# A change to a kernel

A Trainium2 kernel in Tile for eight cores. Each change is traced through the code before it is run; then its result is given, and at the end why.

## The inputs

From the reference program:

~~~python
kernel_name = 'mk_seq_preln_d1_jaxref_r8_008e20'
~~~

The reference program's inputs, by name, type and shape, before any split over the cores:

~~~text
L0_attn_x: bfloat16 [32, 256, 128]
L0_attn_W_in: bfloat16 [512, 128]
L0_attn_conv_w: bfloat16 [256, 1, 4]
L0_attn_conv_b: bfloat16 [256]
L0_attn_W_gate: bfloat16 [96, 256]
L0_attn_W_delta: bfloat16 [256, 64]
L0_attn_delta_bias: bfloat16 [256]
L0_attn_A_log: bfloat16 [256, 16]
L0_attn_D: bfloat16 [256]
L0_attn_W_out: bfloat16 [128, 256]
L0_ffn_gate_w: bfloat16 [8, 128]
L0_ffn_w_gate: bfloat16 [8, 128, 176]
L0_ffn_w_up: bfloat16 [8, 128, 176]
L0_ffn_w_down: bfloat16 [8, 176, 128]
L0_ffn_sw_gate: bfloat16 [128, 352]
L0_ffn_sw_up: bfloat16 [128, 352]
L0_ffn_sw_down: bfloat16 [352, 128]
~~~

## The kernel

This version passes the check below. Parts that the changes do not touch are left out, as marked.

~~~python
import numpy as np
import ml_dtypes
import concourse.bass as bass
from concourse import mybir
from concourse.kernels.custom_comms.mesh import tile_mesh_allgather_device
ALU = mybir.AluOpType
AF = mybir.ActivationFunctionType
BF = mybir.dt.bfloat16
F32 = mybir.dt.float32
AX = mybir.AxisListType.X
CORES = ("core_a", "core_b", "hbm")
GROUPS = [list(range(8))]
H2 = 2
NG = 2
S = 16
E = 8
FE = 176
NF = E * FE
NSH = 352
def input_shard_spec():
    return {"L0_attn_x": (CORES, None, None)}
def kernel(tc, ins, outs):
    nc = tc.nc
    out = outs[0][:, :, :]
    V, G, A, PE, SP = nc.vector, nc.gpsimd, nc.scalar, nc.tensor, nc.sync
    I = {k[3:]: v[(slice(None),) * len(v.shape)] for k, v in ins.items()}
# ... lines 27 to 29 left out
    cst[:, 128:] = np.tile(np.eye(64), (2, 1))
    cst_d = nc.inline_tensor(cst.astype(ml_dtypes.bfloat16), name="cst")
    with (
        tc.tile_pool(name="w", bufs=1) as wp,
        tc.tile_pool(name="act", bufs=1) as ap,
        tc.tile_pool(name="rot", bufs=2) as rp,
        tc.tile_pool(name="dr", bufs=1, space=bass.MemoryType.DRAM) as dp,
        tc.tile_pool(name="psx", bufs=2, space=bass.MemoryType.PSUM) as px,
        tc.tile_pool(name="psm", bufs=3, space=bass.MemoryType.PSUM) as pm,
        tc.tile_pool(name="psy", bufs=1, space=bass.MemoryType.PSUM) as py,
    ):
        def mm_bank(name, dt=F32, cols=512):
            return pm.tile([128, cols], dt, name=name, tag="mm")
        xt = [wp.tile([128, 4, 128], BF, name=f"x{g}") for g in range(NG)]
        xgd = x_d.rearrange("n (t b) d -> (n t) (b d)", b=4)
        cs = wp.tile([128, 192], BF, name="cs")
        ident = cs[:, :128]
        win = wp.tile([128, 4, 128], BF, name="win")
        cw = wp.tile([128, 2, 4], BF, name="cw")
        wg_ = wp.tile([96, 256], BF, name="wgate")
        wd_ = wp.tile([128, 2, 64], BF, name="wdelta")
        cols = wp.tile([128, 3, 2], BF, name="cols")
        alog = wp.tile([128, 2, S], BF, name="alog")
        wo_ = wp.tile([128, 256], BF, name="wout")
        gw_ = wp.tile([8, 128], BF, name="gw")
        SP.dma_start(out=xt[0][:].rearrange("p b d -> p (b d)"), in_=xgd[:128])
        A.dma_start(out=cs[:], in_=cst_d[:, :])
        SP.dma_start(out=win[:], in_=I["attn_W_in"].rearrange("(a p) d -> p a d", p=128))
        A.dma_start(out=cw[:], in_=I["attn_conv_w"].rearrange("(a p) o k -> p a (o k)", p=128))
        SP.dma_start(out=alog[:], in_=I["attn_A_log"].rearrange("(a p) s -> p a s", p=128))
        SP.dma_start(out=xt[1][:].rearrange("p b d -> p (b d)"), in_=xgd[128:])
        SP.dma_start(out=wg_[:], in_=I["attn_W_gate"])
        SP.dma_start(out=wd_[:], in_=I["attn_W_delta"].rearrange("(a p) r -> p a r", p=128))
        SP.dma_start(out=gw_[:], in_=I["ffn_gate_w"])
        SP.dma_start(out=wo_[:], in_=I["attn_W_out"])
        for i, nm_ in enumerate(("attn_conv_b", "attn_delta_bias", "attn_D")):
            G.dma_start(out=cols[:, i], in_=I[nm_].rearrange("(a p) -> p a", p=128))
        xr = wp.tile([128, 4, 2, 128], BF, name="xr")
        wg = wp.tile([128, 14 * 128], BF, name="wg")
        wu = wp.tile([128, 14 * 128], BF, name="wu")
        wdn = wp.tile([128, 14, 128], BF, name="wdn")
# ... lines 71 to 89 left out
        xnT = [ap.tile([128, 2, 259], BF, name=f"xnT{g}") for g in range(NG)]
        u = [ap.tile([128, 2, 2, 256], BF, name=f"u{g}") for g in range(NG)]
        so = [ap.tile([128, 2, 2, 256], BF, name=f"so{g}") for g in range(NG)]
        dl = [ap.tile([128, 2, 2, 256], BF, name=f"dl{g}") for g in range(NG)]
        du = [ap.tile([128, 2, 2, 256], BF, name=f"du{g}") for g in range(NG)]
        duT = [ap.tile([128, 4, 2, 128], BF, name=f"duT{g}") for g in range(NG)]
        dgb = [ap.tile([128, 4, S, 64], BF, name=f"dgb{g}") for g in range(NG)]
        cbc = [ap.tile([128, 2, S, 256], BF, name=f"cbc{g}") for g in range(NG)]
        yg = [ap.tile([128, 2, 256], BF, name=f"yg{n}") for n in range(4)]
        NFB = 20
        fb = [ap.tile([128, 2, 2, 256], BF, name=f"fb{i}") for i in range(NFB)]
        bT = [ap.tile([128, 4, S], BF, name=f"bT{g}") for g in range(NG)]
        npow = wp.tile([128, 4], F32, name="npow")
        colf = wp.tile([128, 3, 2], F32, name="colf")
        wint = wp.tile([128, 4, 256], BF, name="wint")
        wot = wp.tile([128, 2, 128], BF, name="wot")
        wbc = wp.tile([128, 2, 32], BF, name="wbc")
        wz = wp.tile([128, 2, 256], BF, name="wz")
        nega = wp.tile([128, 2, S], F32, name="nega")
        ddiag = wp.tile([128, 2, 128], BF, name="ddiag")
        def ln_stats(src, nb):
            st = rp.tile([128, nb, 6], F32, name="st")
            mv = rp.tile([128, nb, 2], F32, name="mv")
            for b in range(nb):
                V.bn_stats(out=st[:, b, :], in_=src[:, b, :])
            for b in range(nb):
                V.bn_aggr(out=mv[:, b, :], in_=st[:, b, :])
            ve = rp.tile([128, nb], F32, name="ve")
            V.tensor_scalar(out=ve[:], in0=mv[:, :, 1], scalar1=1e-5, scalar2=None, op0=ALU.add)
            rs = rp.tile([128, nb], F32, name="rs")
            G.tensor_tensor(out=rs[:], in0=ve[:], in1=npow[:, :nb], op=ALU.pow)
            return mv, rs
        def normalise(dst, src, mv, rs, nb, eng):
            if eng is A:
                nm = rp.tile([128, nb], F32, name="nm")
                V.scalar_tensor_tensor(out=nm[:], in0=mv[:, :, 0], scalar=-1.0, in1=rs[:], op0=ALU.mult, op1=ALU.mult)
            for b in range(nb):
                if eng is A:
                    A.activation(dst[:, b, :], src[:, b, :], AF.Identity, scale=rs[:, b:b + 1], bias=nm[:, b:b + 1])
                else:
                    V.tensor_scalar(out=dst[:, b, :], in0=src[:, b, :], scalar1=mv[:, b, 0:1], scalar2=rs[:, b:b + 1],
                                    op0=ALU.subtract, op1=ALU.mult)
        wout = wp.tile([128, 2, 128], BF, name="woutT")
        gwc = wp.tile([128, 2, 8], BF, name="gwc")
        wog = wp.tile([128, 2, 2, 8], BF, name="wog")
        xrT = wp.tile([128, 4, 2, 128], BF, name="xrT")
# ... lines 136 to 145 left out
        wuz = wp.tile([128, nsplit, 128], BF, name="wuz")
        gh = wp.tile([8, 2, 128], BF, name="gh")
        def prep_router_rows():
            gs = wp.tile([8, 1], F32, name="gs")
            V.tensor_reduce(out=gs[:], in_=gw_[:], axis=AX, op=ALU.add)
            V.tensor_scalar(out=gs[:], in0=gs[:], scalar1=1.0 / 128, scalar2=None, op0=ALU.mult)
            gf = wp.tile([8, 128], F32, name="gf")
            V.tensor_scalar(out=gf[:], in0=gw_[:], scalar1=gs[:], scalar2=None, op0=ALU.subtract)
            V.tensor_copy(out=gh[:, 0, :], in_=gf[:])
            V.tensor_tensor(out=gh[:, 1, :], in0=gf[:], in1=gh[:, 0, :], op=ALU.subtract)
        def prep_router_T():
            pt = bank("pd", "pt1", BF)
            for i in range(2):
                PE.transpose(pt[:, 256 + 8 * i:264 + 8 * i], gh[:, i, :], ident[:8, :8])
            for a in range(2):
                PE.transpose(pt[:, a * 128:(a + 1) * 128], wo_[:, a * 128:(a + 1) * 128], ident)
            return pt
        def prep_router_evac(pt):
            V.tensor_copy(out=gwc[:], in_=pt[:, 256:272].rearrange("p (i e) -> p i e", i=2))
            V.tensor_copy(out=wout[:], in_=pt[:, :256].rearrange("p (a h) -> p a h", a=2))
        def prep_router():
            prep_router_rows()
            yield
            ptr = prep_router_T()
            yield
            prep_router_evac(ptr)
        def prep_late():
# ... lines 173 to 181 left out
            for n in range(4):
# ... lines 183 to 186 left out
                yield
        def spread_b(eng, g, s0, s1, bs=range(4)):
            n = s1 - s0
            for b in bs:
                eng.tensor_tensor(out=dgb[g][:, b, s0:s1],
                                  in0=cs[:, 128:].unsqueeze(1).broadcast_to([128, n, 64]),
                                  in1=bT[g][:, b, s0:s1].unsqueeze(2).broadcast_to([128, n, 64]), op=ALU.mult)
        def quarter(t, b):
            return t.rearrange("p q (t b) -> p b (q t)", b=4)[:, b, :]
        zero = wp.tile([128, 512], BF, name="zero")
        def bank(tag, name, dt=F32):
            pool, bufs = {"mm": (pm, 3), "x": (px, 2), "y": (py, 2), "pd": (py, 1)}[tag]
            return pool.tile([128, 512 if dt is F32 else 1024], dt, name=name, tag=tag, bufs=bufs)
        def input_stage():
# ... lines 201 to 203 left out
            def warm(n):
                for _ in range(n):
                    PE.matmul(wps[:], zero[:, :128], zero[:], start=True, stop=True)
# ... lines 207 to 215 left out
            dmy = rp.tile([128, 1], F32, name="dmy")
            A.activation(dmy[:], zero[:, 0:1], AF.Silu)
            cwf = rp.tile([128, 2, 4], F32, name="cwf")
            dg = []
            for a in range(2):
                d_ = rp.tile([128, 4, 128], BF, name="dgk")
                dg.append(d_)
            def wint_diag(a):
                for k in range(4):
                    V.tensor_scalar(out=dg[a][:, k, :], in0=ident, scalar1=cwf[:, a, k:k + 1], scalar2=None, op0=ALU.mult)
            def wint_mm(a):
                ps = bank("mm", "ps_wint")
                PE.matmul(ps[:], win[:, a, :], dg[a][:].rearrange("p k h -> p (k h)"), start=True, stop=True)
                return ps[:].rearrange("p (k h) -> p k h", k=4)
            tp = bank("y", "tpx", BF)
            def to_hidden(g, xn):
                o = tp[:, 512 * g:512 * g + 512]
                for b in range(4):
                    PE.transpose(o[:, b * 128:(b + 1) * 128], xn[:, b, :], ident)
                (A.copy if g == 0 else V.tensor_copy)(xnT[g][:, :, 3:].rearrange("p q (t b) -> p q b t", b=4),
                                                      o.rearrange("p (b q t) -> p q b t", b=4, q=2))
# ... lines 237 to 247 left out
            xn0 = rp.tile([128, 4, 128], BF, name="xn", bufs=1)
# ... lines 249 to 257 left out
            wdt = wp.tile([64, 256], BF, name="wdt")
# ... lines 259 to 273 left out
            xn1 = rp.tile([128, 4, 128], BF, name="xn", bufs=1)
# ... lines 275 to 292 left out
        def conv(g, a, tag):
            pu = bank(tag, "pu")
            for k in range(4):
                PE.matmul(pu[:], wint[:, k, a * 128:(a + 1) * 128], xnT[g][:, :, k:k + 256],
                          start=(k == 0), stop=(k == 3))
            pus[g, a] = pu
        def conv_act(g, a):
            A.activation(u[g][:, a].rearrange("p q t -> p (q t)"), pus.pop((g, a))[:], AF.Silu, bias=colf[:, 0, a:a + 1])
        pzs = {}
        def delta(g, tag, ms=(0, 1)):
            for m in ms:
                pz = bank(tag, "pz")
                for a in range(2):
                    PE.matmul(pz[:], wz[:, a, m * 128:(m + 1) * 128], u[g][:, a].rearrange("p q t -> p (q t)"),
                              start=(a == 0), stop=(a == 1))
                pzs[g, m] = pz
        def delta_u(g, m):
            V.tensor_tensor(out=du[g][:, m], in0=dl[g][:, m], in1=u[g][:, m], op=ALU.mult)
        def softplus(g, ms=(0, 1)):
            for m in ms:
                A.activation(dl[g][:, m].rearrange("p q t -> p (q t)"), pzs[g, m][:], AF.Softplus, bias=colf[:, 1, m:m + 1])
        def bc_mm(g):
            pc = bank("mm", "pc")
            for a in range(2):
                PE.matmul(pc[:S, :], wbc[:, a, 16:32], u[g][:, a].rearrange("p q t -> p (q t)"), start=(a == 0), stop=(a == 1))
            pb = bank("mm", "pb")
            for b in range(4):
                for a in range(2):
                    PE.matmul(pb[:, b * S:(b + 1) * S], quarter(u[g][:, a], b), wbc[:, a, :16],
                              start=(a == 0), stop=(a == 1))
            return pb, pc
        def bc_evac(g, pb, pc):
            csb = rp.tile([S, 2, 256], BF, name="csb")
            V.tensor_copy(out=csb[:], in_=pc[:S, :].rearrange("p (q t) -> p q t", q=2))
            V.tensor_copy(out=bT[g][:], in_=pb[:, :64].rearrange("p (b s) -> p b s", b=4))
            cdr = dp.tile([2, S, 256], BF, name=f"cdr{g}")
            SP.dma_start(out=cdr[:, :, :].rearrange("q s t -> s q t"), in_=csb[:])
            for i in range(4):
                for q in range(2):
                    SP.dma_start(out=cbc[g][:, q, 4 * i:4 * i + 4],
                                 in_=cdr[q, 4 * i:4 * i + 4].unsqueeze(0).broadcast_to([128, 4, 256]))
        def outgate(g, tags=("mm", "mm")):
            for a in range(2):
                po = bank(tags[a], "po")
                PE.matmul(po[:], wot[:, a, :], xnT[g][:, :, 3:], start=True, stop=True)
                A.activation(so[g][:, a].rearrange("p q t -> p (q t)"), po[:], AF.Silu)
        tds = {}
        def transpose_du(g, a, tag, evac=True):
            td = bank(tag, "td", BF)
            for b in range(4):
                PE.transpose(td[:, b * 128:(b + 1) * 128], quarter(du[g][:, a], b), ident)
            tds[g, a] = td
            if evac:
                transpose_evac(g, a)
        def transpose_evac(g, a):
            td = tds.pop((g, a))
            V.tensor_copy(out=duT[g][:, :, a, :], in_=td[:, :512].rearrange("p (b h) -> p b h", b=4))
        def first_group():
            conv(1, 1, "mm")
            spread_b(V, 0, 2, 4)
            yield
            delta_u(0, 1)
            yield
            transpose_du(0, 1, "pd")
            yield
            for s0 in (10, 12, 14):
                spread_b(G, 0, s0, s0 + 2)
                yield
                yield
            yield from prep_router()
        def second_group():
            conv_act(1, 0)
            conv_act(1, 1)
            outgate(0, ("mm", "pd"))
            yield
            yield
            yield
            pb, pc = bc_mm(1)
            yield
            bc_evac(1, pb, pc)
            delta(1, "mm", (0,))
            yield
            delta(1, "mm", (1,))
            softplus(1)
            hold[0] = False
            yield
            todo = [(V, s0, b0) for s0 in (0, 2) for b0 in (0, 2)] + [(G, s0, b0) for s0 in range(4, 16, 2) for b0 in (0, 2)]
            def piece(i):
                e, s0, b0 = todo[i]
                spread_b(e, 1, s0, s0 + 2, (b0, b0 + 1))
            for i in (4, 5, 6):
                piece(i)
                yield
            for m in range(2):
                delta_u(1, m)
            piece(7)
            yield
            for a in range(2):
                transpose_du(1, a, "mm")
                piece(8 + a)
                yield
            late = prep_late()
            for i in (0, 1, 2, 3, 10, 11, 12, 13, 14, 15):
                piece(i)
                next(late, None)
                yield
            for _ in late:
                yield
        hold = [False]
        fs = {}
        def exps(g):
            for a in range(2):
                for sp in range(8):
                    i = a * 8 + sp
                    f = fb[(16 * g + i) % NFB]
                    for s in range(2):
                        A.activation(f[:, :, s, 1:], dl[g][:, a, :, 1:], AF.Exp,
                                     scale=nega[:, a, 2 * sp + s:2 * sp + s + 1])
                        fs[g, a, sp] = f
                        yield
        chunks = [(n, a, sp) for a in range(2) for sp in range(8) for n in range(2)]
        chunks += [(n, a, sp) for n in (2, 3) for a in range(2) for sp in range(8)]
        K = len(chunks)
        xbs, chs, yps = {}, {}, {}
        def emit_x(k):
            n, a, sp = chunks[k]
            g, q = divmod(n, 2)
            xb = px.tile([128, 2, 256], F32, name="xb", tag="x")
            for b in range(4):
                PE.matmul(xb[:].rearrange("p s (t b) -> p s b t", b=4)[:, :, b, :], duT[g][64 * q:64 * q + 64, b, a, :],
                          dgb[g][64 * q:64 * q + 64, b, 2 * sp:2 * sp + 2, :], start=True, stop=True)
            xbs[k] = xb
        def emit_scan(k):
            n, a, sp = chunks[k]
            g, q = divmod(n, 2)
            hs = rp.tile([128, 2, 256], BF, name="hs", bufs=5)
            V.tensor_tensor_scan(out=hs[:].rearrange("p s t -> p (s t)"),
                                 data0=fs[g, a, sp][:, q].rearrange("p s t -> p (s t)"),
                                 data1=xbs.pop(k)[:].rearrange("p s t -> p (s t)"),
                                 initial=0.0, op0=ALU.mult, op1=ALU.add)
            ch = rp.tile([128, 2, 256], BF, name="ch", bufs=5)
            (V if k >= K - 2 or (k < 32 and k % 5 == 2) else G).tensor_tensor(out=ch[:], in0=hs[:], in1=cbc[g][:, q, 2 * sp:2 * sp + 2], op=ALU.mult)
            chs[k] = ch
        def emit_y(k):
            n, a, sp = chunks[k]
            g, q = divmod(n, 2)
            if sp == 0:
                yps[n, a] = py.tile([128, 256], F32, name="yp", tag="y", bufs=2)
                PE.matmul(yps[n, a][:], ddiag[:, a, :], u[g][:, a, q, :], start=True, stop=False)
            ch = chs.pop(k)
            for s in range(2):
                PE.matmul(yps[n, a][:], ident, ch[:, s, :], start=False, stop=(sp == 7 and s == 1))
        def emit_yg(k):
            n, a, sp = chunks[k]
            if sp == 7:
                g, q = divmod(n, 2)
                V.tensor_tensor(out=yg[n][:, a], in0=yps.pop((n, a))[:], in1=so[g][:, a, q], op=ALU.mult)
        def stage_c(n, fast):
            ygc = yg[n][:].rearrange("p a (t c) -> p a c t", c=2)
            def project(dst, close, part=(0, 1, 2)):
                for i in part:
                    for c in range(2):
                        if i == 0:
                            PE.matmul(dst[:, c, :], ident, xr[:, n, c, :], start=(c == 0), stop=False)
                        else:
                            PE.matmul(dst[:, c, :], ygc[:, i - 1, c, :], wout[:, i - 1, :], start=False,
                                      stop=(close and c == 1 and i == 2))
            def logits(dst, part=(0, 1, 2)):
                for k in part:
                    for c in range(2):
                        for i in range(2):
                            lhs, rhs = (xrT[:, n, c, :], gwc[:, i, :]) if k == 0 else (ygc[:, k - 1, c, :], wog[:, k - 1, i, :])
                            PE.matmul(dst[:, c * 8:c * 8 + 8], lhs, rhs, start=(k == 0 and c == 0 and i == 0),
                                      stop=(k == 2 and c == 1 and i == 1))
            pp = mm_bank("p1")
            p1 = pp[:, :256].rearrange("p (b d) -> p b d", b=2)
            pl = mm_bank("pl")[:, :16]
            if fast:
                project(p1, True, (0, 1))
                logits(pl, (0, 1))
                yield
                project(p1, True, (2,))
                logits(pl, (2,))
            else:
                project(p1, True)
                logits(pl)
            plv = pl.rearrange("p (b e) -> p b e", b=2)
            if fast:
                x1, lr = p1, plv
            else:
                x1 = rp.tile([128, 2, 128], F32, name="x1")
                lr = rp.tile([128, 2, 8], F32, name="lr")
                A.copy(x1[:], p1)
                A.copy(lr[:], plv)
                yield
            yield
            mv, rs = ln_stats(x1, 2)
            mx = rp.tile([128, 2, 8], F32, name="mx")
            for b in range(2):
                V.max(out=mx[:, b, :], in_=lr[:, b, :])
            mk = rp.tile([128, 2, 8], F32, name="mk")
            V.tensor_tensor(out=mk[:], in0=lr[:], in1=mx[:, :, 1:2].broadcast_to([128, 2, 8]), op=ALU.is_ge)
            yield
            if n < 2:
                yield
            if n == 0:
                outgate(1)
            ls = rp.tile([128, 2, 8], F32, name="ls")
            for b in range(2):
                V.tensor_scalar(out=ls[:, b, :], in0=lr[:, b, :], scalar1=mx[:, b, 0:1], scalar2=rs[:, b:b + 1],
                                op0=ALU.subtract, op1=ALU.mult)
            th = rp.tile([128, 2, 8], F32, name="th")
            A.activation(th[:], ls[:], AF.Tanh, scale=0.5)
            xn = rp.tile([128, 2, 128], BF, name="xn2")
            normalise(xn, x1, mv, rs, 2, V if fast else A)
            yield
            tp = mm_bank("tp2", BF, 1024)
            for b in range(2):
                PE.transpose(tp[:, b * 128:(b + 1) * 128], xn[:, b, :], ident)
            xT = rp.tile([128, 256], BF, name="xT")
            if not fast:
                A.copy(xT[:], tp[:, :256])
            om = rp.tile([128, 2, 8], F32, name="om")
            V.tensor_scalar(out=om[:], in0=th[:], scalar1=-1.0, scalar2=1.0, op0=ALU.mult, op1=ALU.add)
            V.reciprocal(out=om[:], in_=om[:])
            if fast:
                V.tensor_copy(out=xT[:], in_=tp[:, :256])
            ee = rp.tile([128, 2, 2, 8], F32, name="ee")
            V.scalar_tensor_tensor(out=ee[:, 1], in0=om[:], scalar=-0.5, in1=mk[:], op0=ALU.add, op1=ALU.mult)
            V.tensor_scalar(out=ee[:, 0], in0=om[:], scalar1=-0.5, scalar2=None, op0=ALU.add)
            if not fast:
                yield
            zz = rp.tile([128, 2, 2], F32, name="zz")
            V.tensor_reduce(out=zz[:], in_=ee[:], axis=AX, op=ALU.add)
            den = rp.tile([128, 2], F32, name="den")
            V.scalar_tensor_tensor(out=den[:], in0=zz[:, 0, :], scalar=1e-20, in1=zz[:, 1, :], op0=ALU.mult, op1=ALU.add)
            rd = rp.tile([128, 2], F32, name="rd")
            V.reciprocal(out=rd[:], in_=den[:])
            cm = rp.tile([128, 2, 8], BF, name="cm")
            V.scalar_tensor_tensor(out=cm[:], in0=ee[:, 1], scalar=2.5, in1=rd[:].unsqueeze(2).broadcast_to([128, 2, 8]),
                                   op0=ALU.mult, op1=ALU.mult)
            yield
            sgs, ups = {}, {}
            xc = rp.tile([128, 8, 256], BF, name="xc", bufs=2)
            hT = rp.tile([128, 14, 256], BF, name="hT")
            pds = []
            def start_down():
                pds.append(bank("pd", "pd")[:, :256].rearrange("p (c d) -> p c d", c=2))
                project(pds[0], False)
            def gate(jp):
                pg = mm_bank("pg")
                for i in range(2):
                    j = 2 * jp + i
                    PE.matmul(pg[:, i * 256:(i + 1) * 256], wg[:, j * 128:(j + 1) * 128], xT[:], start=True, stop=True)
                sg = rp.tile([128, 512], BF, name="sg", bufs=7)
                A.activation(sg[:], pg[:], AF.Silu)
                sgs[jp] = sg
            def up(jp, evac, tag="mm"):
                pu = bank(tag, "pup")
                for i in range(2):
                    j = 2 * jp + i
                    o = pu[:, i * 256:(i + 1) * 256]
                    if j >= 11:
                        PE.matmul(o, wu[:, j * 128:(j + 1) * 128], xT[:], start=True, stop=True)
                    else:
                        for z_, (e, z) in enumerate(segs[j]):
                            w = wu[:, j * 128:(j + 1) * 128] if z is None else wuz[:, z, :]
                            PE.matmul(o, w, xc[:, e, :], start=(z_ == 0), stop=(z_ == len(segs[j]) - 1))
                if evac:
                    us = rp.tile([128, 512], BF, name="us", bufs=3)
                    A.copy(us[:], pu[:])
                    pu = us
                ups[jp] = pu
            def glu(jp):
                V.tensor_tensor(out=hT[:, 2 * jp:2 * jp + 2, :].rearrange("p j t -> p (j t)"), in0=sgs.pop(jp)[:], in1=ups.pop(jp)[:], op=ALU.mult)
            def down(c, jps):
                for jp in jps:
                    for j in (2 * jp, 2 * jp + 1):
                        PE.matmul(pds[0][:, c, :], hT[:, j, c * 128:(c + 1) * 128], wdn[:, j, :], start=False,
                                  stop=(j == 11 and c == 1))
            if fast:
                gate(6)
                gate(0)
                up(6, False, "x")
                start_down()
                glu(6)
                def comb(e, tag):
                    pcb = bank(tag, "pcb")
                    for i in range(2):
                        for c in range(2):
                            PE.matmul(pcb[:, (2 * i + c) * 128:(2 * i + c + 1) * 128],
                                      cm[:, c, e + i:e + i + 1].broadcast_to([128, 128]), ident, start=True, stop=True)
                    V.tensor_tensor(out=xc[:, e:e + 2, :], in0=xT[:].unsqueeze(1).broadcast_to([128, 2, 256]),
                                    in1=pcb[:].rearrange("p (e t) -> p e t", e=2), op=ALU.mult)
                def down2(jp):
                    for c in range(2):
                        down(c, (jp,))
                comb(0, "x")
                comb(2, "y")
                gate(1)
                up(0, False, "x")
                glu(0)
                comb(4, "y")
                gate(2)
                up(1, False, "y")
                glu(1)
                comb(6, "x")
                gate(3)
                up(2, False, "y")
                glu(2)
                gate(4)
                down2(6)
                up(3, True, "x")
                gate(5)
                up(4, False, "x")
                up(5, True, "y")
                glu(4)
                glu(3)
                glu(5)
                for jp in (0, 1, 2, 4, 3, 5):
                    down2(jp)
            else:
                tcm = mm_bank("tcm", BF, 1024)
                for c in range(2):
                    PE.transpose(tcm[:8, c * 128:(c + 1) * 128], cm[:, c, :], ident)
                cmT = rp.tile([8, 256], BF, name="cmT")
                A.copy(cmT[:], tcm[:8, :256])
                cmd = dp.tile([8, 256], BF, name=f"cmd{n}")
                SP.dma_start(out=cmd[:], in_=cmT[:])
                cmb = rp.tile([128, 8, 256], BF, name="cmb", bufs=1)
                SP.dma_start(out=cmb[:], in_=cmd[:, :].unsqueeze(0).broadcast_to([128, 8, 256]))
                gate(6)
                gate(0)
                yield
                up(6, True)
                gate(1)
                yield
                glu(6)
                gate(2)
                yield
                yield
                gate(3)
                for e in (3, 4, 5, 6, 7):
                    G.tensor_tensor(out=xc[:, e:e + 1], in0=xT[:].unsqueeze(1), in1=cmb[:, e:e + 1], op=ALU.mult)
                for e0, e1 in ((0, 3),):
                    V.tensor_tensor(out=xc[:, e0:e1], in0=xT[:].unsqueeze(1).broadcast_to([128, e1 - e0, 256]),
                                    in1=cmb[:, e0:e1], op=ALU.mult)
                yield
                up(0, True)
                up(1, True)
                gate(4)
                yield
                for jp in (2, 4):
                    up(jp, True)
                    up(jp + 1, True)
                    glu(jp - 2)
                    glu(jp - 1)
                    if jp == 2:
                        gate(5)
                    yield
                start_down()
                glu(4)
                glu(5)
                for c in range(2):
                    down(c, (6, 0))
                yield
                for c in range(2):
                    down(c, (1, 2, 3))
                yield
                for c in range(2):
                    down(c, (4, 5))
            res = rp.tile([128, 2, 128], BF, name="res")
            A.copy(res[:], pds[0])
            every = rp.tile([128, 8, 256], BF, name="every", bufs=1)
            tile_mesh_allgather_device(tc, every[:], res[:].rearrange("p c d -> p (c d)"), "R p f -> S p R f",
                                       replica_groups=GROUPS)
            SP.dma_start(out=out.rearrange("(r n) (t c) d -> n t r (c d)", n=4, c=2)[n], in_=every[:])
        def run(gen):
            for _ in gen:
                pass
        ET = mybir.EngineType
        with tc.manual_schedule(engines={ET.DVE, ET.Activation, ET.PE, ET.Pool}):
            input_stage()
            ex0, ex1 = exps(0), exps(1)
            def step(gen, n):
                for _ in range(n):
                    next(gen, None)
            step(ex0, 4)
            emit_x(0)
            BURST = 6
            side = []
            starts = {0: [first_group()], BURST: [second_group()], 34: [stage_c(0, False)], 38: [stage_c(1, False)], 51: [stage_c(2, False)]}
            LAG = 3
            for k in range(K):
                if k + 1 < K:
                    emit_x(k + 1)
                if k == BURST:
                    hold[0] = True
                if not hold[0]:
                    for _ in range(2):
                        if next(ex0, True) is True:
                            next(ex1, None)
                if k < K:
                    emit_scan(k)
                if k >= LAG:
                    emit_y(k - LAG)
                if k >= LAG + 1:
                    emit_yg(k - LAG - 1)
                side += starts.get(k, [])
                for gen in list(side):
                    try:
                        next(gen)
                    except StopIteration:
                        side.remove(gen)
            last = stage_c(3, True)
            for k in range(K - LAG, K):
                if k == K - 1:
                    next(last)
                emit_y(k)
            emit_yg(K - 1)
            while next(last, True) is None:
                for gen in side:
                    next(gen, None)
            for gen in side:
                run(gen)
~~~

## The check

Each version is built for the chip and then run in the instruction-level simulator with its race detector on. The run must end, and the outputs must be finite and agree with the reference within bounds. A version can fail by a data race, a semaphore race, a deadlock, NaN or inf, wrong values, a read of memory that it has not written, or a refusal by the build. The simulator fills memory that was never written with NaN and refuses most reads of bytes that still belong to an earlier tile. Tile gives a tile its slot at its first write; tiles of one tag take their slots in the order in which the code first writes them, while other ready work may be reordered; a deadlock over slots is found when the kernel is built. The race detector takes semaphore waits and drains, with what follows from them, as order. Queue order serves between TensorE's matmuls and transposes, except in the row-tile case below; on another engine it does not order a compute instruction's write after an earlier compute instruction's read, whatever the distance. It also counts as data races, when nothing orders them, two engines on one PSUM bank and 32-partition quadrant, reads included; two matmuls from different row tiles of one tiling mode into one bank and quadrant; and two Pool instructions in which different Q7 cores both read or both write the same 16 partitions, the cores being counted from each operand's start partition. A wait on an engine's compute instruction covers its earlier compute instructions. Most reads of SBUF or PSUM bytes last written under another tensor's name are refused, padding included.

## Change 1, to the kernel above

~~~diff
--- before.py
+++ after.py
@@ -447,113 +447,150 @@
             if sp == 7:
                 g, q = divmod(n, 2)
                 V.tensor_tensor(out=yg[n][:, a], in0=yps.pop((n, a))[:], in1=so[g][:, a, q], op=ALU.mult)
-        def stage_c(n, fast):
-            ygc = yg[n][:].rearrange("p a (t c) -> p a c t", c=2)
-            def project(dst, close, part=(0, 1, 2)):
+        R = {}
+        def router(ns, fast):
+            nb = 2 * len(ns)
+            pp = mm_bank("p1")
+            p1 = pp[:, :nb * 128].rearrange("p (b d) -> p b d", d=128)
+            pl = pp[:, 256:272] if nb == 2 else mm_bank("pl")[:, :nb * 8]
+            def project(part):
                 for i in part:
-                    for c in range(2):
+                    for b in range(nb):
+                        n, c = ns[b // 2], b % 2
                         if i == 0:
-                            PE.matmul(dst[:, c, :], ident, xr[:, n, c, :], start=(c == 0), stop=False)
+                            PE.matmul(p1[:, b, :], ident, xr[:, n, c, :], start=(b == 0), stop=False)
                         else:
-                            PE.matmul(dst[:, c, :], ygc[:, i - 1, c, :], wout[:, i - 1, :], start=False,
-                                      stop=(close and c == 1 and i == 2))
-            def logits(dst, part=(0, 1, 2)):
+                            PE.matmul(p1[:, b, :], ygc(n)[:, i - 1, c, :], wout[:, i - 1, :], start=False,
+                                      stop=(nb > 2 and b == nb - 1 and i == 2))
+            def logits(part):
                 for k in part:
-                    for c in range(2):
+                    for b in range(nb):
+                        n, c = ns[b // 2], b % 2
                         for i in range(2):
-                            lhs, rhs = (xrT[:, n, c, :], gwc[:, i, :]) if k == 0 else (ygc[:, k - 1, c, :], wog[:, k - 1, i, :])
-                            PE.matmul(dst[:, c * 8:c * 8 + 8], lhs, rhs, start=(k == 0 and c == 0 and i == 0),
-                                      stop=(k == 2 and c == 1 and i == 1))
-            pp = mm_bank("p1")
-            p1 = pp[:, :256].rearrange("p (b d) -> p b d", b=2)
-            pl = mm_bank("pl")[:, :16]
+                            lhs, rhs = (xrT[:, n, c, :], gwc[:, i, :]) if k == 0 else (ygc(n)[:, k - 1, c, :], wog[:, k - 1, i, :])
+                            PE.matmul(pl[:, b * 8:b * 8 + 8], lhs, rhs, start=(nb > 2 and k == 0 and b == 0 and i == 0),
+                                      stop=(k == 2 and b == nb - 1 and i == 1))
             if fast:
-                project(p1, True, (0, 1))
-                logits(pl, (0, 1))
-                yield
-                project(p1, True, (2,))
-                logits(pl, (2,))
+                project((0, 1))
+                logits((0, 1))
+                yield
+                project((2,))
+                logits((2,))
             else:
-                project(p1, True)
-                logits(pl)
-            plv = pl.rearrange("p (b e) -> p b e", b=2)
+                project((0, 1, 2))
+                logits((0, 1, 2))
+            lr = pl.rearrange("p (b e) -> p b e", e=8)
+            yield
+            st = rp.tile([128, nb, 6], F32, name=f"st{nb}", bufs=1)
+            mv = rp.tile([128, nb, 2], F32, name=f"mv{nb}", bufs=1)
+            for b in range(nb):
+                V.bn_stats(out=st[:, b, :], in_=p1[:, b, :])
+            for b in range(nb):
+                V.bn_aggr(out=mv[:, b, :], in_=st[:, b, :])
+            ve = rp.tile([128, nb], F32, name=f"ve{nb}", bufs=1)
+            V.tensor_scalar(out=ve[:], in0=mv[:, :, 1], scalar1=1e-5, scalar2=4.0, op0=ALU.add, op1=ALU.mult)
+            rh = rp.tile([128, nb], F32, name=f"rh{nb}", bufs=1)
+            G.tensor_tensor(out=rh[:], in0=ve[:], in1=npow[:, :nb], op=ALU.pow)
+            mx = rp.tile([128, nb, 8], F32, name=f"mx{nb}", bufs=1)
+            for b in range(nb):
+                V.max(out=mx[:, b, :], in_=lr[:, b, :])
+            xn = rp.tile([128, nb, 128], BF, name=f"xn{nb}", bufs=1)
+            mk = rp.tile([128, nb, 8], F32, name=f"mk{nb}", bufs=1)
             if fast:
-                x1, lr = p1, plv
+                for b in range(nb):
+                    V.tensor_scalar(out=xn[:, b, :], in0=p1[:, b, :], scalar1=mv[:, b, 0:1], scalar2=None, op0=ALU.subtract)
+            V.tensor_tensor(out=mk[:], in0=lr[:], in1=mx[:, :, 1:2].broadcast_to([128, nb, 8]), op=ALU.is_ge)
+            yield
+            if nb == 4:
+                yield
+                outgate(1, ("mm", "pd"))
+            hb = rp.tile([128, nb], F32, name=f"hb{nb}", bufs=1)
+            V.scalar_tensor_tensor(out=hb[:], in0=mx[:, :, 0], scalar=-1.0, in1=rh[:], op0=ALU.mult, op1=ALU.mult)
+            th = rp.tile([128, nb, 8], F32, name=f"th{nb}", bufs=1)
+            if fast:
+                dgr = rp.tile([128, nb, 128], BF, name="dgr", bufs=1)
+                for b in range(nb):
+                    V.tensor_scalar(out=dgr[:, b, :], in0=ident, scalar1=rh[:, b:b + 1], scalar2=2.0, op0=ALU.mult, op1=ALU.mult)
             else:
-                x1 = rp.tile([128, 2, 128], F32, name="x1")
-                lr = rp.tile([128, 2, 8], F32, name="lr")
-                A.copy(x1[:], p1)
-                A.copy(lr[:], plv)
-                yield
-            yield
-            mv, rs = ln_stats(x1, 2)
-            mx = rp.tile([128, 2, 8], F32, name="mx")
-            for b in range(2):
-                V.max(out=mx[:, b, :], in_=lr[:, b, :])
-            mk = rp.tile([128, 2, 8], F32, name="mk")
-            V.tensor_tensor(out=mk[:], in0=lr[:], in1=mx[:, :, 1:2].broadcast_to([128, 2, 8]), op=ALU.is_ge)
-            yield
-            if n < 2:
-                yield
-            if n == 0:
-                outgate(1)
-            ls = rp.tile([128, 2, 8], F32, name="ls")
-            for b in range(2):
-                V.tensor_scalar(out=ls[:, b, :], in0=lr[:, b, :], scalar1=mx[:, b, 0:1], scalar2=rs[:, b:b + 1],
-                                op0=ALU.subtract, op1=ALU.mult)
-            th = rp.tile([128, 2, 8], F32, name="th")
-            A.activation(th[:], ls[:], AF.Tanh, scale=0.5)
-            xn = rp.tile([128, 2, 128], BF, name="xn2")
-            normalise(xn, x1, mv, rs, 2, V if fast else A)
-            yield
-            tp = mm_bank("tp2", BF, 1024)
-            for b in range(2):
-                PE.transpose(tp[:, b * 128:(b + 1) * 128], xn[:, b, :], ident)
-            xT = rp.tile([128, 256], BF, name="xT")
+                r2 = rp.tile([128, nb], F32, name=f"r2{nb}", bufs=1)
+                V.tensor_scalar(out=r2[:], in0=rh[:], scalar1=2.0, scalar2=None, op0=ALU.mult)
+                nm = rp.tile([128, nb], F32, name=f"nm{nb}", bufs=1)
+                V.scalar_tensor_tensor(out=nm[:], in0=mv[:, :, 0], scalar=-1.0, in1=r2[:], op0=ALU.mult, op1=ALU.mult)
+            for b in range(nb):
+                A.activation(th[:, b, :], lr[:, b, :], AF.Tanh, scale=rh[:, b:b + 1], bias=hb[:, b:b + 1])
             if not fast:
-                A.copy(xT[:], tp[:, :256])
-            om = rp.tile([128, 2, 8], F32, name="om")
+                for b in range(nb):
+                    A.activation(xn[:, b, :], p1[:, b, :], AF.Identity, scale=r2[:, b:b + 1], bias=nm[:, b:b + 1])
+            yield
+            xT = rp.tile([128, nb * 128], BF, name=f"xT{nb}", bufs=1)
+            if fast:
+                tp = mm_bank("tp2")
+                for b in range(nb):
+                    PE.matmul(tp[:, b * 128:(b + 1) * 128], xn[:, b, :], dgr[:, b, :], start=True, stop=True)
+            else:
+                tp = mm_bank("tp2", BF, 1024)
+                for b in range(nb):
+                    PE.transpose(tp[:, b * 128:(b + 1) * 128], xn[:, b, :], ident)
+                A.copy(xT[:], tp[:, :nb * 128])
+            om = rp.tile([128, nb, 8], F32, name=f"om{nb}", bufs=1)
             V.tensor_scalar(out=om[:], in0=th[:], scalar1=-1.0, scalar2=1.0, op0=ALU.mult, op1=ALU.add)
             V.reciprocal(out=om[:], in_=om[:])
             if fast:
-                V.tensor_copy(out=xT[:], in_=tp[:, :256])
-            ee = rp.tile([128, 2, 2, 8], F32, name="ee")
+                V.tensor_copy(out=xT[:], in_=tp[:, :nb * 128])
+            ee = rp.tile([128, 2, nb, 8], F32, name=f"ee{nb}", bufs=1)
             V.scalar_tensor_tensor(out=ee[:, 1], in0=om[:], scalar=-0.5, in1=mk[:], op0=ALU.add, op1=ALU.mult)
             V.tensor_scalar(out=ee[:, 0], in0=om[:], scalar1=-0.5, scalar2=None, op0=ALU.add)
-            if not fast:
-                yield
-            zz = rp.tile([128, 2, 2], F32, name="zz")
+            zz = rp.tile([128, 2, nb], F32, name=f"zz{nb}", bufs=1)
             V.tensor_reduce(out=zz[:], in_=ee[:], axis=AX, op=ALU.add)
-            den = rp.tile([128, 2], F32, name="den")
+            den = rp.tile([128, nb], F32, name=f"den{nb}", bufs=1)
             V.scalar_tensor_tensor(out=den[:], in0=zz[:, 0, :], scalar=1e-20, in1=zz[:, 1, :], op0=ALU.mult, op1=ALU.add)
-            rd = rp.tile([128, 2], F32, name="rd")
-            V.reciprocal(out=rd[:], in_=den[:])
-            cm = rp.tile([128, 2, 8], BF, name="cm")
-            V.scalar_tensor_tensor(out=cm[:], in0=ee[:, 1], scalar=2.5, in1=rd[:].unsqueeze(2).broadcast_to([128, 2, 8]),
+            V.reciprocal(out=den[:], in_=den[:])
+            cm = rp.tile([128, nb, 8], BF, name=f"cm{nb}", bufs=1)
+            V.scalar_tensor_tensor(out=cm[:], in0=ee[:, 1], scalar=2.5, in1=den[:].unsqueeze(2).broadcast_to([128, nb, 8]),
                                    op0=ALU.mult, op1=ALU.mult)
-            yield
+            for i, n in enumerate(ns):
+                R[n] = (xT[:, 256 * i:256 * i + 256], cm[:, 2 * i:2 * i + 2, :])
+            if nb == 4:
+                yield
+                tcm = mm_bank("tcm", BF, 1024)
+                for b in range(nb):
+                    PE.transpose(tcm[:8, b * 128:(b + 1) * 128], cm[:, b, :], ident)
+                cmT = rp.tile([8, 512], BF, name="cmT", bufs=1)
+                A.copy(cmT[:], tcm[:8, :512])
+                cmd = dp.tile([8, 512], BF, name="cmd")
+                SP.dma_start(out=cmd[:], in_=cmT[:])
+                R["cmd"] = cmd
+        def ygc(n):
+            return yg[n][:].rearrange("p a (t c) -> p a c t", c=2)
+        def experts(n, mode):
+            xT, cm = R[n]
             sgs, ups = {}, {}
             xc = rp.tile([128, 8, 256], BF, name="xc", bufs=2)
             hT = rp.tile([128, 14, 256], BF, name="hT")
             pds = []
             def start_down():
                 pds.append(bank("pd", "pd")[:, :256].rearrange("p (c d) -> p c d", c=2))
-                project(pds[0], False)
+                dst = pds[0]
+                for c in range(2):
+                    PE.matmul(dst[:, c, :], ident, xr[:, n, c, :], start=(c == 0), stop=False)
+                for i in range(2):
+                    for c in range(2):
+                        PE.matmul(dst[:, c, :], ygc(n)[:, i, c, :], wout[:, i, :], start=False, stop=False)
             def gate(jp):
                 pg = mm_bank("pg")
                 for i in range(2):
                     j = 2 * jp + i
-                    PE.matmul(pg[:, i * 256:(i + 1) * 256], wg[:, j * 128:(j + 1) * 128], xT[:], start=True, stop=True)
+                    PE.matmul(pg[:, i * 256:(i + 1) * 256], wg[:, j * 128:(j + 1) * 128], xT, start=True, stop=True)
                 sg = rp.tile([128, 512], BF, name="sg", bufs=7)
                 A.activation(sg[:], pg[:], AF.Silu)
                 sgs[jp] = sg
-            def up(jp, evac, tag="mm"):
+            def up(jp, evac=True, tag="mm"):
                 pu = bank(tag, "pup")
                 for i in range(2):
                     j = 2 * jp + i
                     o = pu[:, i * 256:(i + 1) * 256]
                     if j >= 11:
-                        PE.matmul(o, wu[:, j * 128:(j + 1) * 128], xT[:], start=True, stop=True)
+                        PE.matmul(o, wu[:, j * 128:(j + 1) * 128], xT, start=True, stop=True)
                     else:
                         for z_, (e, z) in enumerate(segs[j]):
                             w = wu[:, j * 128:(j + 1) * 128] if z is None else wuz[:, z, :]
@@ -563,45 +600,48 @@
                     A.copy(us[:], pu[:])
                     pu = us
                 ups[jp] = pu
-            def glu(jp):
-                V.tensor_tensor(out=hT[:, 2 * jp:2 * jp + 2, :].rearrange("p j t -> p (j t)"), in0=sgs.pop(jp)[:], in1=ups.pop(jp)[:], op=ALU.mult)
-            def down(c, jps):
+            def glu(jp, eng=V):
+                eng.tensor_tensor(out=hT[:, 2 * jp:2 * jp + 2, :].rearrange("p j t -> p (j t)"), in0=sgs.pop(jp)[:],
+                                  in1=ups.pop(jp)[:], op=ALU.mult)
+            def down(*jps):
                 for jp in jps:
-                    for j in (2 * jp, 2 * jp + 1):
-                        PE.matmul(pds[0][:, c, :], hT[:, j, c * 128:(c + 1) * 128], wdn[:, j, :], start=False,
-                                  stop=(j == 11 and c == 1))
-            if fast:
+                    for c in range(2):
+                        for j in (2 * jp, 2 * jp + 1):
+                            PE.matmul(pds[0][:, c, :], hT[:, j, c * 128:(c + 1) * 128], wdn[:, j, :], start=False,
+                                      stop=(j == 11 and c == 1))
+            def weights(e, tag="mm"):
+                pcb = bank(tag, "pcb")
+                for i in range(2):
+                    for c in range(2):
+                        PE.matmul(pcb[:, (2 * i + c) * 128:(2 * i + c + 1) * 128],
+                                  cm[:, c, e + i:e + i + 1].broadcast_to([128, 128]), ident, start=True, stop=True)
+                return pcb[:].rearrange("p (e t) -> p e t", e=2)
+            def weigh(eng, e0, e1, w):
+                eng.tensor_tensor(out=xc[:, e0:e1], in0=xT.unsqueeze(1).broadcast_to([128, e1 - e0, 256]), in1=w, op=ALU.mult)
+            if mode == "tail":
                 gate(6)
                 gate(0)
                 up(6, False, "x")
                 start_down()
                 glu(6)
-                def comb(e, tag):
-                    pcb = bank(tag, "pcb")
-                    for i in range(2):
-                        for c in range(2):
-                            PE.matmul(pcb[:, (2 * i + c) * 128:(2 * i + c + 1) * 128],
-                                      cm[:, c, e + i:e + i + 1].broadcast_to([128, 128]), ident, start=True, stop=True)
-                    V.tensor_tensor(out=xc[:, e:e + 2, :], in0=xT[:].unsqueeze(1).broadcast_to([128, 2, 256]),
-                                    in1=pcb[:].rearrange("p (e t) -> p e t", e=2), op=ALU.mult)
-                def down2(jp):
-                    for c in range(2):
-                        down(c, (jp,))
-                comb(0, "x")
-                comb(2, "y")
+                weigh(V, 0, 2, weights(0, "x"))
+                w2 = weights(2, "y")
                 gate(1)
+                weigh(V, 2, 4, w2)
                 up(0, False, "x")
                 glu(0)
-                comb(4, "y")
+                w4 = weights(4, "y")
+                weigh(V, 4, 6, w4)
                 gate(2)
                 up(1, False, "y")
+                w6 = weights(6, "x")
                 glu(1)
-                comb(6, "x")
+                weigh(V, 6, 8, w6)
                 gate(3)
                 up(2, False, "y")
                 glu(2)
                 gate(4)
-                down2(6)
+                down(6)
                 up(3, True, "x")
                 gate(5)
                 up(4, False, "x")
@@ -609,64 +649,72 @@
                 glu(4)
                 glu(3)
                 glu(5)
-                for jp in (0, 1, 2, 4, 3, 5):
-                    down2(jp)
+                down(0, 1, 2, 4, 3, 5)
             else:
-                tcm = mm_bank("tcm", BF, 1024)
-                for c in range(2):
-                    PE.transpose(tcm[:8, c * 128:(c + 1) * 128], cm[:, c, :], ident)
-                cmT = rp.tile([8, 256], BF, name="cmT")
-                A.copy(cmT[:], tcm[:8, :256])
-                cmd = dp.tile([8, 256], BF, name=f"cmd{n}")
-                SP.dma_start(out=cmd[:], in_=cmT[:])
                 cmb = rp.tile([128, 8, 256], BF, name="cmb", bufs=1)
-                SP.dma_start(out=cmb[:], in_=cmd[:, :].unsqueeze(0).broadcast_to([128, 8, 256]))
-                gate(6)
-                gate(0)
-                yield
-                up(6, True)
-                gate(1)
-                yield
-                glu(6)
-                gate(2)
-                yield
-                yield
-                gate(3)
-                for e in (3, 4, 5, 6, 7):
-                    G.tensor_tensor(out=xc[:, e:e + 1], in0=xT[:].unsqueeze(1), in1=cmb[:, e:e + 1], op=ALU.mult)
-                for e0, e1 in ((0, 3),):
-                    V.tensor_tensor(out=xc[:, e0:e1], in0=xT[:].unsqueeze(1).broadcast_to([128, e1 - e0, 256]),
-                                    in1=cmb[:, e0:e1], op=ALU.mult)
-                yield
-                up(0, True)
-                up(1, True)
-                gate(4)
-                yield
-                for jp in (2, 4):
-                    up(jp, True)
-                    up(jp + 1, True)
-                    glu(jp - 2)
-                    glu(jp - 1)
-                    if jp == 2:
-                        gate(5)
-                    yield
-                start_down()
-                glu(4)
-                glu(5)
-                for c in range(2):
-                    down(c, (6, 0))
-                yield
-                for c in range(2):
-                    down(c, (1, 2, 3))
-                yield
-                for c in range(2):
-                    down(c, (4, 5))
+                def spread_w(e):
+                    A.copy(cmb[:, e:e + 2], weights(e))
+                def wv(e0, e1):
+                    weigh(V, e0, e1, cmb[:, e0:e1])
+                def wg1(e):
+                    weigh(G, e, e + 1, cmb[:, e:e + 1])
+                if mode == "mid":
+                    SP.dma_start(out=cmb[:], in_=R["cmd"][:, 256 * n:256 * n + 256].unsqueeze(0).broadcast_to([128, 8, 256]))
+                    steps = [
+                        (gate, 6, gate, 0),
+                        (up, 6, gate, 1),
+                        (glu, 6, gate, 2),
+                        (wv, (0, 3), wg1, 3, wg1, 4, gate, 3),
+                        (up, 0, up, 1, wg1, 5, gate, 4),
+                        (up, 2, glu, 0, glu, 1, wg1, 6, gate, 5),
+                        (up, 3, glu, 2, wg1, 7),
+                        (up, 4, glu, 3),
+                        (up, 5, glu, 4),
+                        (start_down, (), down, (6, 0, 1), glu, 5),
+                        (down, (2, 3)),
+                        (down, (4, 5)),
+                    ]
+                else:
+                    steps = [
+                        (spread_w, 0, spread_w, 2, gate, 6),
+                        (spread_w, 4, spread_w, 6, wv, (0, 2), gate, 0),
+                        (up, 6, wv, (2, 4), wg1, 4, wg1, 5, gate, 1),
+                        (up, 0, glu, 6, gate, 2, gate, 3, wg1, 6, wg1, 7),
+                        (up, 1, up, 2, glu, 0),
+                        (up, 3, glu, 1, glu, 2, gate, 4, gate, 5),
+                        (up, 4, glu, 3),
+                        (up, 5, glu, 4, start_down, (), down, (6, 0, 1)),
+                        (glu, 5, down, (2, 3)),
+                        (down, (4, 5)),
+                    ]
+                for i, st_ in enumerate(steps):
+                    for fn, arg in zip(st_[::2], st_[1::2]):
+                        fn(*(arg if isinstance(arg, tuple) else (arg,)))
+                    if i + 1 < len(steps):
+                        yield
             res = rp.tile([128, 2, 128], BF, name="res")
             A.copy(res[:], pds[0])
             every = rp.tile([128, 8, 256], BF, name="every", bufs=1)
             tile_mesh_allgather_device(tc, every[:], res[:].rearrange("p c d -> p (c d)"), "R p f -> S p R f",
                                        replica_groups=GROUPS)
             SP.dma_start(out=out.rearrange("(r n) (t c) d -> n t r (c d)", n=4, c=2)[n], in_=every[:])
+        def first_pair():
+            yield from router((0, 1), False)
+            yield
+            gens = [experts(0, "mid")]
+            i = 0
+            while gens:
+                for g_ in list(gens):
+                    if next(g_, True) is True:
+                        gens.remove(g_)
+                i += 1
+                if i == 6:
+                    gens.append(experts(1, "mid"))
+                yield
+        def third():
+            yield from router((2,), False)
+            yield
+            yield from experts(2, "late")
         def run(gen):
             for _ in gen:
                 pass
@@ -681,7 +729,7 @@
             emit_x(0)
             BURST = 6
             side = []
-            starts = {0: [first_group()], BURST: [second_group()], 34: [stage_c(0, False)], 38: [stage_c(1, False)], 51: [stage_c(2, False)]}
+            starts = {0: [first_group()], BURST: [second_group()], 35: [first_pair()], 51: [third()]}
             LAG = 3
             for k in range(K):
                 if k + 1 < K:
@@ -704,14 +752,14 @@
                         next(gen)
                     except StopIteration:
                         side.remove(gen)
-            last = stage_c(3, True)
+                if k == K - 2:
+                    last = router((3,), True)
+                    next(last)
             for k in range(K - LAG, K):
-                if k == K - 1:
-                    next(last)
                 emit_y(k)
             emit_yg(K - 1)
-            while next(last, True) is None:
-                for gen in side:
-                    next(gen, None)
+            next(last)
             for gen in side:
                 run(gen)
+            run(last)
+            run(experts(3, "tail"))
~~~

### Trace

1. The hunks, in order.
- `stage_c` becomes `router(ns, fast)`, run on (0,1) together, on (2,) and on (3,). It touches mm banks (`p1`, `pl`, `tp2`, `tcm`), per-`nb` `rp` tags with bufs=1, and one DRAM tile `cmd` [8,512].
- For `nb == 2`, `pl` moves into columns 256:272 of the `p1` bank, and its matmuls lose `start`.
- The reciprocal root is halved (`rh`), and the Tanh takes scale and bias from `rh` and `hb`. The fast path transposes by a matmul against `dgr`.
- `outgate(1)` uses banks mm and pd.
- `experts(n, mode)` has step tables for "mid" and "late", and straight code for "tail". It touches `cmb`, `xc`, `hT`, `sg`, `us`, pd, x and y.
- `first_pair` and `third` drive these. Starts become 35 and 51; the last router starts at k = 62, and what remains after its second `next(last)` follows the side generators.

2. Is `yg` written before it is read? Chunks n=0 and n=1 with a=1, sp=7 are k=30 and 31. `emit_yg(k - LAG - 1)` emits them at trips 34 and 35, before the side generators of trip 35. For n=2 the last chunk is 47, emitted at trip 51, where `third` starts. For n=3, a=0 is chunk 55, emitted at trip 59, so `project((0, 1))` at 62 is covered. Chunk 63 is emitted by `emit_yg(K - 1)` before the second `next(last)`, which does part 2. All reads follow their writes.

3. Do the shared-bank logits accumulate on stale data? With nb=2 the first matmul is `start=(b == 0)` at i=0, on 128 partitions. As the Trainium skill's PSUM page states, that clears the bits of the whole 2 KiB bank in the quadrants written, and a later matmul without the flag overwrites where the bit is clear. Project matmuls set only columns 0..255. The first logits matmul into 256:264 therefore overwrites, i=1 accumulates, and b=1 starts clear at 264:272. No later start hits this bank. With nb=4, `p1` fills 4·128 = 512 fp32, exactly one bank, and `pl` has its own bank with one start. The stop is set only on the group's last matmul; the PSUM page gives that flag no effect. Sound.

4. V and A both read the `p1` bank: `bn_stats`, `max`, then Tanh and Identity. They are accesses of one tile, which Tile serialises per bank. PE has finished its writes before these reads begin. No unordered conflict.

5. The arithmetic. `ve` = 4(var+1e-5), and `rh`, its power with `npow`, takes the place of 0.5·rs. `hb` = -mx·rh, so Tanh sees 0.5·rs·(lr-mx), as the removed `ls` gave. The non-fast path uses `r2` = 2·rh. Fast: `xn` = p1-mean, and `dgr` = ident·rh·2, so `xn.T @ dgr` is [d, token] scaled per token: the wanted transpose. Each block has start=True, but nothing accumulates across blocks. `npow[:, :nb]` reaches 4 of 4 columns; its fill is among omitted lines.

6. Trips of `first_pair`: 35, 36, 37, 38 (`outgate`, Tanh, `xn`), 39 (`xT`, `cm`), 40 (`tcm`, `cmd`), 41 experts(0) step 0. At the sixth pass (k=46) experts(1) is appended; its step 0 runs at 47, and step 11 at 58. `third` runs 51, 52, 53 (`xn`), 54 (`cm`), 55 experts(2) step 0. Step 8 is at 63 and step 9 in the closing `run(gen)`. `outgate(1)` at 38 precedes the first use of `so[1]`, chunk 39 at trip 43.

7. Can mm slots deadlock? At 35..38 the router holds two of three; `outgate` a=0 takes the third and A evacuates it at once; a=1 goes to pd. At 51 `third` takes one. At 52 experts(1) takes `up(2)` and `gate(5)`; at 53 `up(3)` needs a slot before `third` releases `p1`. If slots rotated strictly, that would be a cycle, since `up(3)` would wait for `p1`. Tile however allocates from a free pool. The passing code also requires this: its fast stage held `p1` and `pl` while stage_c(2) emitted `up(4)` and `up(5)`, two mm tiles through one slot, before `p1` was read. Here the slot of `up(2)` is freed by its `A.copy`, emitted earlier. Closed.

8. pd has one slot. experts(0) holds it 50..52, experts(1) 56..58, experts(2) from 62 to its `A.copy(res[:], pds[0])` in `run(gen)`, and experts(3) after that. The `outgate` use at 38 is read at once. Releases always precede the next first write. `prep_late` is partly left out; by the visible yields its start is at k=18.

9. `us`, bufs=3: experts(0) has 0, 1, 2 live at step 5, up 6 having been freed. At k=48 up 4 and experts(1)'s up 6 are live; at k=49 up 5 makes three, then `glu(4)` and `glu(6)` free two. Late: at step 4, ups 0, 1, 2 after `glu(6)`; step 5's `up(3)` follows `glu(0)`. `sg`, bufs=7: experts(1)'s gates 6 and 0 at 47 come after 6, 0, 1, 2 were consumed. Never over.

10. `cmb`, bufs=1: experts(0)'s last read is `wg1` 7 at step 6 (k=47), just before experts(1)'s DMA in the same trip. experts(1)'s last read is at 53; `spread_w` 0 comes at 55. `xc` and `hT`, two slots: experts(2) writes at 56 and 58, after experts(0) ended at 52. Tail x, y: `up(0)` follows `glu(6)`, `up(1)` on y follows the read of `w2`, `w6` follows the read of `weights(0)`. Every release is earlier.

11. Is each `xc[e]` written before its `up`? With 176 columns per expert, jp 0..5 need experts {0,1}, {1,2}, {2,3,4}, {4,5}, {5,6,7}, {7}. Mid writes 0..4 at step 3, 5 at step 4, 6 at step 5, 7 at step 6, against ups 0, 1 at 4, then 2 at 5, 3 at 6, 4 at 7. Late writes 0..5 by step 2 and 6, 7 at step 3; up 4 is at step 6. Tail weighs 4..5 before `up(2)` and 6..7 before `up(4)`. Each `down` follows its `glu`.

12. Is R[2] overwritten by router 3, since `xT2` and `cm2` have one slot? Before `run(last)` only mm banks are touched; side generators are drained first, so all readers of R[2] are emitted earlier. `xT4` is shared by experts 0 and 1 in disjoint halves and allocated once. `cmT` columns 256n + 128c match `R["cmd"][:, 256 * n:...]`.

13. Engine legality: Pool gets only SBUF operands (`cmb`, `xT`, `ve`, `npow`). V takes at most one PSUM input. `tcm` and `tp2` in BF use at most 512 of 1024 columns. The large new tiles add 4608 bytes, against 5120 removed; the small per-`nb` tiles are not counted here.

14. No fault was met. The riskiest new accesses are the logits without `start` in the `p1` bank, closed by `start=(b == 0)` in `project`, and the mm slot at k=53, closed by the free pool and `A.copy(us[:], pu[:])`. The forecast is a pass, with remaining doubt over left-out lines.

Verdict before the run: it passes the check (chance of passing: 85 in 100).

### Result

The version passed the check.

## Why change 1 passed

A near version read memory that it had not written, or went out of bounds:

~~~text
concourse.bass_interp.WorkerFailure: Worker process crashed during simulation: 1 (exit code 1), 2 (exit code 1), 3 (exit code 1), 4 (exit code 1), 5 (exit code 1), 6 (exit code 1), 7 (exit code 1), 8 (exit code 1)
Worker 1 raised RuntimeError: Attempt to read data for sbuf tensor xc_1226 (id: 199) accessed memory that's uninitialized
(The other workers' errors are in this exception's `raised`, and on stderr.)
~~~

From that version to this one:

~~~diff
--- before.py
+++ after.py
@@ -462,5 +462,5 @@
                         else:
                             PE.matmul(p1[:, b, :], ygc(n)[:, i - 1, c, :], wout[:, i - 1, :], start=False,
-                                      stop=(b == nb - 1 and i == 2))
+                                      stop=(nb > 2 and b == nb - 1 and i == 2))
             def logits(part):
                 for k in part:
@@ -665,9 +665,9 @@
                         (up, 6, gate, 1),
                         (glu, 6, gate, 2),
-                        (wv, (0, 3), wg1, 3, gate, 3),
-                        (up, 0, up, 1, wg1, 4, gate, 4),
-                        (up, 2, glu, 0, glu, 1, wg1, 5, gate, 5),
-                        (up, 3, glu, 2, wg1, 6),
-                        (up, 4, glu, 3, wg1, 7),
+                        (wv, (0, 3), wg1, 3, wg1, 4, gate, 3),
+                        (up, 0, up, 1, wg1, 5, gate, 4),
+                        (up, 2, glu, 0, glu, 1, wg1, 6, gate, 5),
+                        (up, 3, glu, 2, wg1, 7),
+                        (up, 4, glu, 3),
                         (up, 5, glu, 4),
                         (start_down, (), down, (6, 0, 1), glu, 5),
~~~

The place that could most easily have broken is the order of `wg1` and `up` in the "mid" table of `experts`. With `FE = 176`, columns of `up(4)` (j = 8, 9) run from 1024 to 1279 and touch experts 5 (880 to 1055), 6 (1056 to 1231) and 7 (1232 to 1407). All three `xc` slices must therefore be written earlier in program order. The passing table has `(up, 3, glu, 2, wg1, 7)` one step ahead of `(up, 4, glu, 3)`.

The near version had `(up, 4, glu, 3, wg1, 7)`: the matmul on `xc[:, 7]` was issued before the Pool multiply that fills it. Tile orders a read after writes already issued, so nothing held it back. Its message, `sbuf tensor xc_1226 ... accessed memory that's uninitialized`, names the tile but not the reader; the diff leaves only `up(4)`, since only the `wg1` moves concern `xc` and the other ups of that table follow their writes: expert 4 before `up(2)`, 5 before `up(3)`, 6 before `up(4)`.

The other differing line drops a `stop` flag, which the Trainium skill's PSUM page gives no effect on hardware; the printed message is not about it. The deciding rule, that most reads of unwritten memory are refused, as this one was, comes from the check and the message.

The trace in hindsight. Step 11 decided it: its map {0,1}, {1,2}, {2,3,4}, {4,5}, {5,6,7}, {7} recounts correctly from 176 columns per expert and 256 per `jp`, and 7 at step 6 does precede `up(4)` at step 7. It rests partly on `segs`, whose lines are left out. Step 5 leaves the fill of `npow` unseen, and step 8 leaves part of `prep_late`. The last step ranks the `p1` bank and the mm slot as riskiest; the near version broke at step 11's place instead. The pass settles the mm-slot doubt of step 7 for the build, and the unseen parts for these inputs in the simulator; on the chip, not run.

To carry over. When a step table moves slice writes between engines' steps, map each matmul's columns to the slices it reads and check that every slice's write is issued in an earlier step, especially where one matmul pair spans three slices.
